# Gated feed-forward stage: source of the up-projection maxima and the dequantise step of the gated activations

A Trainium2 kernel in raw Bass, reviewed for correctness before it was run.

## The reference

~~~python
import numpy as np
import jax
import jax.numpy as jnp
def _softmax(x, axis=-1):
    return jax.nn.softmax(x, axis=axis)
def _gelu(x):
    return jax.nn.gelu(x, approximate=True)
def _silu(x):
    return jax.nn.silu(x)
def _sigmoid(x):
    return jax.nn.sigmoid(x)
def _layernorm(x, axis=-1, eps=1e-05):
    m = jnp.mean(x, axis=axis, keepdims=True)
    v = jnp.var(x, axis=axis, keepdims=True)
    return (x - m) / jnp.sqrt(v + eps)
def _scatter_add(tgt, idx, src, axis=0):
    return tgt.at[idx].add(src)
def _segment_sum(src, seg, n):
    return jax.ops.segment_sum(src, seg, n)
kernel_name = 'mk_perceiver_d1_seqx_r4_9c0083'
def setup_inputs(seed: int=0):
    np.random.seed(seed)
    _w = jnp.asarray
    def _rec_inputs():
        import jax
        import jax.numpy as jnp
        _rk = jax.random.key(seed)
        x = -0.0002928 + 1 * jax.random.normal(jax.random.fold_in(_rk, 1), (2, 256, 256), jnp.float32)
        _lenS = 256 - jax.random.randint(jax.random.fold_in(_rk, 7), (2,), 0, max(1, 256 // 4) + 1, jnp.int32)
        _lenS2 = 4096 - jax.random.randint(jax.random.fold_in(_rk, 8), (2,), 0, max(1, 4096 // 4) + 1, jnp.int32)
        _ctx_1024P = jax.random.normal(jax.random.fold_in(_rk, 11), (2, 16, 256), jnp.float32)
        _ctx_1024c = jax.random.dirichlet(jax.random.fold_in(_rk, 511), 0.3 * jnp.ones((16,), jnp.float32), (2, 4096))
        _ctx_1024t = jnp.einsum('bsk,bkd->bsd', _ctx_1024c, _ctx_1024P)
        _ctx_1024t = _ctx_1024t * jax.lax.rsqrt(jnp.mean(jnp.square(_ctx_1024t)) + 1e-12) * 0.953939
        ctx_1024 = 4.13588e-05 + 0.999923 * (_ctx_1024t + 0.3 * jax.random.normal(jax.random.fold_in(_rk, 611), (2, 4096, 256), jnp.float32))
        return (x, ctx_1024)
    x, ctx_1024 = _rec_inputs()
    def _L0_xattn_setup():
        import jax, jax.numpy as jnp
        import numpy as np
        HIDDEN = 256
        HEADS = 16
        HEAD_DIM = 64
        key = jax.random.key(seed)
        ks = jax.random.split(key, 7)
        B, Q, K = (2, 512, 1024)
        s = 1.0 / np.sqrt(HIDDEN)
        return {'query': jax.random.normal(ks[0], (B, Q, HIDDEN), dtype=jnp.float32), 'key': jax.random.normal(ks[1], (B, K, HIDDEN), dtype=jnp.float32), 'value': jax.random.normal(ks[2], (B, K, HIDDEN), dtype=jnp.float32), 'w_q': jax.random.normal(ks[3], (HIDDEN, HEADS * HEAD_DIM), dtype=jnp.float32) * s, 'w_k': jax.random.normal(ks[4], (HIDDEN, HEADS * HEAD_DIM), dtype=jnp.float32) * s, 'w_v': jax.random.normal(ks[5], (HIDDEN, HEADS * HEAD_DIM), dtype=jnp.float32) * s, 'w_o': jax.random.normal(ks[6], (HEADS * HEAD_DIM, HIDDEN), dtype=jnp.float32) * s}
    _L0_xattn_all = _L0_xattn_setup()
    _L0_xattn_in = {k: v for k, v in _L0_xattn_all.items() if k in ('w_q', 'w_k', 'w_v', 'w_o')}
    del _L0_xattn_all
    def _L0_attn_setup():
        import jax, jax.numpy as jnp
        import numpy as np
        D_MODEL = 256
        N_HEADS = 16
        DIM_HEAD = 64
        NUM_MEM_KV = 16
        INNER = N_HEADS * DIM_HEAD
        key = jax.random.key(seed)
        ks = jax.random.split(key, 8)
        s = 0.02
        x = jax.random.normal(ks[0], (2, 512, D_MODEL), dtype=jnp.float32)
        Wq = jax.random.normal(ks[1], (D_MODEL, INNER), dtype=jnp.float32) * s
        Wkv = jax.random.normal(ks[2], (D_MODEL, 2 * INNER), dtype=jnp.float32) * s
        Wo = jax.random.normal(ks[3], (INNER, D_MODEL), dtype=jnp.float32) * s
        pre_proj = jax.random.normal(ks[4], (N_HEADS, N_HEADS), dtype=jnp.float32)
        post_proj = jax.random.normal(ks[5], (N_HEADS, N_HEADS), dtype=jnp.float32)
        mem_k = jax.random.normal(ks[6], (N_HEADS, NUM_MEM_KV, DIM_HEAD), dtype=jnp.float32)
        mem_v = jax.random.normal(ks[7], (N_HEADS, NUM_MEM_KV, DIM_HEAD), dtype=jnp.float32)
        return {'x': x, 'Wq': Wq, 'Wkv': Wkv, 'Wo': Wo, 'pre_proj': pre_proj, 'post_proj': post_proj, 'mem_k': mem_k, 'mem_v': mem_v}
    _L0_attn_all = _L0_attn_setup()
    _L0_attn_in = {k: v for k, v in _L0_attn_all.items() if k in ('Wq', 'Wkv', 'Wo', 'pre_proj', 'post_proj', 'mem_k', 'mem_v')}
    del _L0_attn_all
    def _L0_ffn_setup():
        import jax, jax.numpy as jnp
        import numpy as np
        BLOCK = 32
        W_BITS = 4
        ACT_BITS = 16
        def act_qdq(x):
            qmax = 2.0 ** (ACT_BITS - 1) - 1.0
            scale = jnp.maximum(jnp.max(jnp.abs(x)) / qmax, 1e-12)
            return jnp.clip(jnp.round(x / scale), -qmax - 1.0, qmax) * scale
        def fixed_qdq_u16(x):
            scale = 1.0 / 65536.0
            return jnp.clip(jnp.round(x / scale), 0.0, 65535.0) * scale
        def lpbq_dequant(w):
            O, I = w.shape
            qmax = 2.0 ** (W_BITS - 1) - 1.0
            wb = w.reshape(O, I // BLOCK, BLOCK)
            s = jnp.maximum(jnp.max(jnp.abs(wb), axis=-1, keepdims=True) / qmax, 1e-12)
            wq = jnp.clip(jnp.round(wb / s), -qmax - 1.0, qmax) * s
            return wq.reshape(O, I)
        key = jax.random.key(seed)
        k1, k2, k3, k4 = jax.random.split(key, 4)
        B, S, H, I = (2, 1024, 256, 768)
        x = jax.random.normal(k1, (B, S, H), jnp.float32)
        w_gate = jax.random.normal(k2, (I, H), jnp.float32) * 0.02
        w_up = jax.random.normal(k3, (I, H), jnp.float32) * 0.02
        w_down = jax.random.normal(k4, (H, I), jnp.float32) * 0.02
        return {'x': x, 'w_gate': w_gate, 'w_up': w_up, 'w_down': w_down}
    _L0_ffn_all = _L0_ffn_setup()
    _L0_ffn_in = {k: v for k, v in _L0_ffn_all.items() if k in ('w_gate', 'w_up', 'w_down')}
    del _L0_ffn_all
    return {'x': x, 'ctx_1024': ctx_1024, 'L0_xattn_w_q': _L0_xattn_in['w_q'], 'L0_xattn_w_k': _L0_xattn_in['w_k'], 'L0_xattn_w_v': _L0_xattn_in['w_v'], 'L0_xattn_w_o': _L0_xattn_in['w_o'], 'L0_attn_Wq': _L0_attn_in['Wq'], 'L0_attn_Wkv': _L0_attn_in['Wkv'], 'L0_attn_Wo': _L0_attn_in['Wo'], 'L0_attn_pre_proj': _L0_attn_in['pre_proj'], 'L0_attn_post_proj': _L0_attn_in['post_proj'], 'L0_attn_mem_k': _L0_attn_in['mem_k'], 'L0_attn_mem_v': _L0_attn_in['mem_v'], 'L0_ffn_w_gate': _L0_ffn_in['w_gate'], 'L0_ffn_w_up': _L0_ffn_in['w_up'], 'L0_ffn_w_down': _L0_ffn_in['w_down']}
def reference(x, ctx_1024, L0_xattn_w_q, L0_xattn_w_k, L0_xattn_w_v, L0_xattn_w_o, L0_attn_Wq, L0_attn_Wkv, L0_attn_Wo, L0_attn_pre_proj, L0_attn_post_proj, L0_attn_mem_k, L0_attn_mem_v, L0_ffn_w_gate, L0_ffn_w_up, L0_ffn_w_down):
    import jax
    import jax.numpy as jnp
    def _L0_xattn_ref(query, key, value, w_q, w_k, w_v, w_o):
        import jax, jax.numpy as jnp
        import numpy as np
        HIDDEN = 256
        HEADS = 16
        HEAD_DIM = 64
        B, Q, _ = query.shape
        Kl = key.shape[1]
        scale = HEAD_DIM ** (-0.5)
        q = (query @ w_q).reshape(B, Q, HEADS, HEAD_DIM).transpose(0, 2, 1, 3)
        k = (key @ w_k).reshape(B, Kl, HEADS, HEAD_DIM).transpose(0, 2, 1, 3)
        v = (value @ w_v).reshape(B, Kl, HEADS, HEAD_DIM).transpose(0, 2, 1, 3)
        scores = jnp.einsum('bhqd,bhkd->bhqk', q, k) * scale
        attn = jax.nn.softmax(scores, axis=-1)
        out = jnp.einsum('bhqk,bhkd->bhqd', attn, v)
        out = out.transpose(0, 2, 1, 3).reshape(B, Q, HEADS * HEAD_DIM)
        return out @ w_o
    def _L0_attn_ref(x, Wq, Wkv, Wo, pre_proj, post_proj, mem_k, mem_v):
        import jax, jax.numpy as jnp
        import numpy as np
        D_MODEL = 256
        N_HEADS = 16
        DIM_HEAD = 64
        NUM_MEM_KV = 16
        INNER = N_HEADS * DIM_HEAD
        b, n, _ = x.shape
        scale = DIM_HEAD ** (-0.5)
        q = x @ Wq
        kv = x @ Wkv
        k, v = jnp.split(kv, 2, axis=-1)
        split_heads = lambda t: t.reshape(b, n, N_HEADS, DIM_HEAD).transpose(0, 2, 1, 3)
        q, k, v = (split_heads(q), split_heads(k), split_heads(v))
        mk = jnp.broadcast_to(mem_k[None], (b, N_HEADS, NUM_MEM_KV, DIM_HEAD))
        mv = jnp.broadcast_to(mem_v[None], (b, N_HEADS, NUM_MEM_KV, DIM_HEAD))
        k = jnp.concatenate([mk, k], axis=2)
        v = jnp.concatenate([mv, v], axis=2)
        dots = jnp.einsum('bhid,bhjd->bhij', q, k) * scale
        dots = jnp.einsum('bhij,hk->bkij', dots, pre_proj)
        i, j = (dots.shape[-2], dots.shape[-1])
        causal = jnp.triu(jnp.ones((i, j), dtype=bool), k=j - i + 1)
        mask_value = jnp.finfo(dots.dtype).min
        dots = jnp.where(causal[None, None], mask_value, dots)
        attn = jax.nn.softmax(dots, axis=-1)
        attn = jnp.einsum('bhij,hk->bkij', attn, post_proj)
        out = jnp.einsum('bhij,bhjd->bhid', attn, v)
        out = out.transpose(0, 2, 1, 3).reshape(b, n, INNER)
        return out @ Wo
    def _L0_ffn_ref(x, w_gate, w_up, w_down):
        import jax, jax.numpy as jnp
        import numpy as np
        BLOCK = 32
        W_BITS = 4
        ACT_BITS = 16
        def act_qdq(x):
            qmax = 2.0 ** (ACT_BITS - 1) - 1.0
            scale = jnp.maximum(jnp.max(jnp.abs(x)) / qmax, 1e-12)
            return jnp.clip(jnp.round(x / scale), -qmax - 1.0, qmax) * scale
        def fixed_qdq_u16(x):
            scale = 1.0 / 65536.0
            return jnp.clip(jnp.round(x / scale), 0.0, 65535.0) * scale
        def lpbq_dequant(w):
            O, I = w.shape
            qmax = 2.0 ** (W_BITS - 1) - 1.0
            wb = w.reshape(O, I // BLOCK, BLOCK)
            s = jnp.maximum(jnp.max(jnp.abs(wb), axis=-1, keepdims=True) / qmax, 1e-12)
            wq = jnp.clip(jnp.round(wb / s), -qmax - 1.0, qmax) * s
            return wq.reshape(O, I)
        x = act_qdq(x)
        up = act_qdq(x @ lpbq_dequant(w_up).T)
        gate = act_qdq(x @ lpbq_dequant(w_gate).T)
        sig = fixed_qdq_u16(jax.nn.sigmoid(gate))
        gate = act_qdq(gate * sig)
        o = act_qdq(gate * up)
        return o @ lpbq_dequant(w_down).T
    x = x + _L0_xattn_ref(_layernorm(x, axis=-1), ctx_1024, ctx_1024, L0_xattn_w_q, L0_xattn_w_k, L0_xattn_w_v, L0_xattn_w_o)
    x = x + _L0_attn_ref(_layernorm(x, axis=-1), L0_attn_Wq, L0_attn_Wkv, L0_attn_Wo, L0_attn_pre_proj, L0_attn_post_proj, L0_attn_mem_k, L0_attn_mem_v)
    x = x + _L0_ffn_ref(_layernorm(x, axis=-1), L0_ffn_w_gate, L0_ffn_w_up, L0_ffn_w_down)
    return x
_drawn_inputs = setup_inputs
def setup_inputs(seed=0):
    import zlib
    import numpy as np
    out = dict(_drawn_inputs(seed))
    spreads = {}
    factors = {'L0_ffn_w_gate': 2.694}
    for name, (base, spread) in spreads.items():
        noise = np.random.default_rng([zlib.crc32(name.encode()), seed]).standard_normal(out[name].shape)
        drawn = base * np.exp(spread * noise) if base else spread * noise
        out[name] = jnp.asarray(drawn.astype(out[name].dtype))
    for name, factor in factors.items():
        out[name] = (out[name] * factor).astype(out[name].dtype)
    return out
~~~

## The kernel before

This version passed the check below.

Parts that the change does not touch are left out, as marked.

~~~python
from contextlib import ExitStack
import concourse.bass as bass
from concourse import mybir
F32 = mybir.dt.float32
F32R = mybir.dt.float32r
ALU = mybir.AluOpType
ACT = mybir.ActivationFunctionType
X = mybir.AxisListType.X
P = 128
BATCH, SEQ, D = 2, 256, 256
CTX = 4096
HEADS, DH = 16, 64
INNER = HEADS * DH
TOK_TILES = BATCH * SEQ // P
QT = SEQ // P
DC = D // P
PAIRS = HEADS // 2
SCALE = DH ** -0.5
EPS = 1e-5
class Resources:
    def __init__(self, nc, stack):
        self.nc, self.stack = nc, stack
    def sbuf(self, name, shape, dtype=F32):
        return self.stack.enter_context(self.nc.sbuf_tensor(name, shape, dtype))
    def psum(self, name, shape, dtype=F32):
        return self.stack.enter_context(self.nc.psum_tensor(name, shape, dtype))
    def sem(self, name):
        return self.stack.enter_context(self.nc.semaphore(name))
# ... lines 29 to 31 left out
NORMALISED = 3 * TOK_TILES
def normalise_rows(dve, x, out, stats, moments, chain, inverse_std):
# ... lines 34 to 42 left out
    for t in range(TOK_TILES):
        dve.tensor_scalar(out[:, t, :], x[:, t, :], moments[:, t, 0:1], moments[:, t, 1:2],
                          ALU.subtract, ALU.mult).then_inc(chain, 1)
    assert n + TOK_TILES == NORMALISED
def invert_std(pool, moments, power, chain, inverse_std):
    pool.memset(power[:, :], -0.5).then_inc(inverse_std, 1)
    pool.wait_ge(chain, 2 * TOK_TILES)
    pool.tensor_scalar(moments[:, :, 1], moments[:, :, 1], EPS, None, ALU.add).then_inc(inverse_std, 1)
    pool.wait_ge(inverse_std, 2)
    pool.tensor_tensor(moments[:, :, 1], moments[:, :, 1], power[:, :], ALU.pow).then_inc(inverse_std, 1)
def cross_attention(nc, x, ctx_in, w_q, w_k, w_v, w_o, x_res, ident):
    CHUNK = 512
    STEPS = CTX // CHUNK
    KT = CHUNK // P
    LOAD = 4
    LOADS = CTX // P // LOAD
    HALF = CTX // P // 2
    PAIR = 2 * DH
    V_TILES = HALF // STEPS
    A, B = 0, 1
    with ExitStack() as stack:
# ... lines 64 to 101 left out
        SLOTS = 1 + len(more_rows)
# ... lines 103 to 168 left out
        def pair_after(it):
            return None if it + 1 == BATCH * PAIRS else (it + 1, (it + 1) // PAIRS, (it + 1) % PAIRS)
        def opened_before(it):
            return it % PAIRS > 0
# ... lines 173 to 179 left out
        def context_low(dve, n):
            keys = slice(n % LOADS * CHUNK, (n % LOADS + 1) * CHUNK)
            for c, bank in enumerate(context_banks(n)):
                dve.wait_ge(ctx_high, DC * n + c + 1)
                dve.tensor_tensor(ctxT_lo[:, c, keys], bank, ctxT_hi[:, c, keys].bitcast(F32), ALU.subtract
                                  ).then_inc(ctx_low, 1)
        def next_group(b, i, j):
            last_pair = isinstance(i, int) and i == PAIRS - 1 and b < BATCH - 1
            return (b + 1) * LOADS + j - 1 if last_pair and j > 0 else None
        def is_first(it):
            return isinstance(it, int) and it == 0
# ... lines 191 to 196 left out
        def _(sp):
# ... lines 198 to 204 left out
            for b in range(BATCH):
# ... lines 206 to 213 left out
                def body(it, b, i, parity):
# ... lines 215 to 220 left out
                    for j in range(1, STEPS, 2):
# ... lines 222 to 224 left out
                        sp.dma_start(k_ones[DH:P, B, keys].bitcast(F32), k_split[DH:P, B, keys].bitcast(F32)).then_inc(k_copied[B], 16)
                    if pair_after(it) is not None:
                        sp.wait_ge(w_low, it + 1)
                        sp.wait_ge(wq_copied, it + 1)
# ... lines 229 to 231 left out
        def _(pool):
# ... lines 233 to 242 left out
            def body(it, b, i, parity):
                pool.wait_ge(w_high, it + 1)
                pool.tensor_tensor(w_lo[:, :, :], w_raw[:, :, PAIR:], w_hi[:, :, :].bitcast(F32),
                                   ALU.subtract).then_inc(w_low, 1)
                pool.wait_ge(w_low, it + 1)
                for j in range(STEPS):
# ... lines 249 to 251 left out
                    pool.tensor_tensor(k_split[DH:P, A, keys], keys_staged[j % 2][0:DH], k_split[0:DH, A, keys].bitcast(F32),
                                       ALU.subtract).then_inc(k_low[A], 1)
                    pool.tensor_tensor(k_split[0:DH, B, keys], keys_staged[j % 2][DH:P], k_split[DH:P, B, keys].bitcast(F32),
                                       ALU.subtract).then_inc(k_low[B], 1)
                for h in (A, B):
                    pool.wait_ge(k_low[h], STEPS * (it + 1))
# ... lines 258 to 261 left out
        def _(act):
# ... lines 263 to 279 left out
            def body(it, b, i, parity):
# ... lines 281 to 285 left out
                for j in range(STEPS + 1):
                    if j < STEPS:
# ... lines 288 to 298 left out
                        act.activation(keys_staged[j % 2], ps[:, :], ACT.Copy).then_inc(k_staged, 1)
                    if j < STEPS and values_behind(i, j) is not None:
                        copy_v(b, i, parity, values_behind(i, j))
                for j in values_left(i):
# ... lines 303 to 305 left out
                for j in range(STEPS):
# ... lines 307 to 315 left out
                    if j == 0:
                        copy_v(b, i, parity, STEPS - 1)
                    if j == 3 and pair_after(it) is not None:
                        split_weights(*pair_after(it))
                    if next_group(b, i, j) is not None:
                        context_high(act, next_group(b, i, j))
                if next_group(b, i, STEPS) is not None:
                    context_high(act, next_group(b, i, STEPS))
            for b in range(BATCH):
# ... lines 325 to 332 left out
        def _(dve):
            dve.wait_ge(x_loaded, 16)
            normalise_rows(dve, x_res, xn, stats, moments, norm_chain, inverse_std)
            def divide(before):
# ... lines 337 to 339 left out
                wait_past(dve, y_made, before)
                dve.tensor_tensor(outT[:, :], out_ps[:, SEQ:2 * SEQ], recip, ALU.mult).then_inc(outT_ready, 1)
            def add_output(before, b):
                dve.wait_ge(y_made, before + 1)
# ... lines 344 to 346 left out
            def body(it, b, i, parity):
                def low_queries():
                    dve.wait_ge(q_high, 4 * it + 4)
                    dve.tensor_tensor(q_low_max[0:DH, A, :], v_ps[0:DH, 0:SEQ], q_twice[0:DH, A, :].bitcast(F32),
                                      ALU.subtract).then_inc(q_low, 1)
                    dve.tensor_tensor(q_low_max[DH:P, B, :], v_ps[DH:P, 0:SEQ], q_twice[DH:P, B, :].bitcast(F32),
                                      ALU.subtract).then_inc(q_low, 1)
                low_queries()
                for j in range(STEPS):
# ... lines 356 to 365 left out
                dve.wait_ge(max_chain, 2 * it + 1)
                dve.tensor_scalar(neg_max[:, :, 0:P:DH], row_max[:, :, :], -1.0, None, ALU.mult
                                  ).then_inc(max_chain, 1)
                dve.wait_ge(maxT_made, it + 1)
                dve.tensor_copy(q_low_max[0:DH, B, :], k_ps[0][0:DH, 0:SEQ]).then_inc(max_ready, 1)
                for j in range(STEPS):
                    for h in (A, B):
# ... lines 373 to 376 left out
                        else:
                            dve.wait_ge(sum_done, n - 1)
                            dve.tensor_tensor(prob_sum[:, h, :], prob_sum[:, h, :], probs[:, j % 2, h, :], ALU.add
                                              ).then_inc(sum_done, 1)
                    if next_group(b, i, j) is not None:
                        context_low(dve, next_group(b, i, j))
                dve.wait_ge(sum_done, 2 * STEPS * (it + 1))
# ... lines 384 to 387 left out
                dve.tensor_tensor(prob_sum[:, :, 0:SEQ], prob_sum[:, :, 0:SEQ], prob_sum[:, :, SEQ:2 * SEQ],
                                  ALU.add).then_inc(fold_done, 1)
                if next_group(b, i, STEPS) is not None:
                    context_low(dve, next_group(b, i, STEPS))
            for b in range(BATCH):
# ... lines 393 to 402 left out
        def _(pe):
# ... lines 404 to 430 left out
            def project_k(it, j):
                passes = passes_of()
                for n, (w, s, c) in enumerate(passes):
                    last = mm(k_ps[j % 2][:, :], w[:, c, 0:PAIR], s[:, c, j * CHUNK:(j + 1) * CHUNK],
                              start=(n == 0), stop=(n == len(passes) - 1))
                last.then_inc(k_made, 1)
            def project_v(it, b, i, parity, j):
# ... lines 438 to 440 left out
                for (m, half, for_next), t in todo:
# ... lines 442 to 449 left out
                    for n, (w, s, c) in enumerate(passes):
                        last = mm(v_bank(m)[:, t * 2 * PAIR:t * 2 * PAIR + width], s[:, c, tile * P:(tile + 1) * P],
                                  w[:, c, PAIR:PAIR + width], start=(n == 0), stop=(n == len(passes) - 1))
                    if t == V_TILES - 1:
                        last.then_inc(v_made, 1)
# ... lines 455 to 479 left out
            def product_with_v(it, b, i, parity, j):
                if j == 0:
                    pe.wait_ge(v_copied, v_before(b, i) + len(v_pieces(b, i, parity, 0)) * STEPS)
                pe.wait_ge(exp_done, 2 * (STEPS * it + j) + 2)
                for t in range(KT):
# ... lines 485 to 512 left out
            def body(it, b, i, parity):
                if not opened_before(it):
                    open_pair(it, b, i)
                for j in range(2, STEPS):
# ... lines 517 to 525 left out
                    if j == 4 and it > 0:
                        project_output(it - 1)
                    if values_behind(i, j) is not None:
                        project_v(it, b, i, parity, values_behind(i, j))
                scores_for_max(it, STEPS - 2)
# ... lines 531 to 541 left out
                for h in (A, B):
                    pe.wait_ge(k_copied[h], 8 * STEPS * (it + 1))
                group = 2 if ring_of(b, i) == len(score_ring) else 1
                for first in range(0, STEPS, group):
                    for j in range(first, first + group):
                        for h in (A, B):
                            scores_by_keys(it, b, i, j, h)
                    for j in range(max(first - 1, 0), first + group - 1):
                        product_with_v(it, b, i, parity, j)
                    if next_group(b, i, first) is not None:
                        transpose_context(next_group(b, i, first))
                if pair_after(it) is not None and opened_before(it + 1):
                    open_pair(*pair_after(it))
                product_with_v(it, b, i, parity, STEPS - 1)
                if next_group(b, i, STEPS) is not None:
                    transpose_context(next_group(b, i, STEPS))
            for b in range(BATCH):
# ... lines 559 to 569 left out
MEM = 16
KEYS = MEM + SEQ
ROWS = P // HEADS
GPS = 2
STEP_ROWS = GPS * ROWS
SA_STEPS = SEQ // STEP_ROWS + 1
STEP_ALL = BATCH * SA_STEPS
MIX_RING = 3
LAG = 3
RING = LAG + 1
KT = 2
NEAR = MEM + P
SECOND = P - MEM
LOW = -3.0e38
FF = 768
FC = FF // P
BLOCK = 32
NB = FF * D // P // BLOCK
W_MAX = 2.0 ** 3 - 1.0
ROUND = 1.5 * 2.0 ** 23
TINY = 1e-12
WT_BANKS = FF * D // P // 512
GATE, UP, DOWN = range(3)
W_OPS = 9
W_PARTS = 6
# ... lines 595 to 597 left out
def quantise_weight(dve, part, w, scales, chain, done):
# ... lines 599 to 605 left out
    elif part == 2:
        dve.wait_ge(chain, done + 2)
        dve.scalar_tensor_tensor(top, bottom, -1.0, top, ALU.mult, ALU.max).then_inc(chain, 1)
        dve.wait_ge(chain, done + 3)
        dve.tensor_scalar(scale, top, 1.0 / W_MAX, TINY, ALU.mult, ALU.max).then_inc(chain, 1)
        dve.wait_ge(chain, done + 4)
        dve.reciprocal(inverse, scale).then_inc(chain, 1)
    elif part == 3:
        dve.wait_ge(chain, done + 5)
        dve.tensor_tensor(w, w, inverse.unsqueeze(2).to_broadcast(blocks), ALU.mult).then_inc(chain, 1)
    elif part == 4:
        dve.wait_ge(chain, done + 6)
        dve.tensor_scalar(w, w, ROUND, ROUND, ALU.add, ALU.subtract).then_inc(chain, 1)
        dve.wait_ge(chain, done + 7)
        dve.tensor_scalar(w, w, W_MAX, -W_MAX - 1.0, ALU.min, ALU.max).then_inc(chain, 1)
    else:
        dve.wait_ge(chain, done + 8)
        dve.tensor_tensor(w, w, scale.unsqueeze(2).to_broadcast(blocks), ALU.mult).then_inc(chain, 1)
def transpose_weight(pe, w, row_tiles, k, out, ident):
    width = FF * D // P // row_tiles
    c, t = k // row_tiles, k % row_tiles
    return pe.transpose(out, w[:, t * width + c * P:t * width + (c + 1) * P], ident[:, :])
def self_attention(nc, w_q, w_kv, w_o, pre_proj, post_proj, mem_k, mem_v, w_gate, w_up, w_down, hidden_wT,
                   downT, x_res, ident):
    with ExitStack() as stack:
# ... lines 631 to 683 left out
        hidden_chain = r.sem("hidden_chain")
        hidden_made = r.sem("hidden_made2")
        hidden_copied = r.sem("hidden_copied2")
        down_in = r.sem("down_in")
# ... lines 688 to 724 left out
        Q, K, V, V_LAST = range(4)
        projections = ([(kind, n) for n in range(PAIRS) for kind in (Q, K)] +
                       [(V, n) for n in range(2 * BATCH * KT)] + [(V_LAST, n) for n in range(2)])
        NQK = 2 * PAIRS
        NPROJ = len(projections)
        ALL_REGROUPED = 16 * HEADS
# ... lines 731 to 734 left out
        def hidden_at(n):
            return n // 2 if n > 0 and n % 2 == 1 and n // 2 < 2 * WT_BANKS else None
        def mix_bank(n):
            return bank[4 + n % MIX_RING]
# ... lines 739 to 747 left out
        def mixed_view(n, place, at):
            i, count = groups_of(n)[0] * ROWS - at, len(groups_of(n))
            return place[:, :, i:i + count * ROWS].rearrange("p k (g r) -> p g k r", r=ROWS)
        def post_view(n, rows, at):
            count = len(groups_of(n))
            return post_bank(n)[0:rows, at:at + count * P].rearrange("p (g k r) -> p g k r", g=count, k=HEADS)
        def copies_until(n):
# ... lines 755 to 768 left out
        FAR_AT = SA_STEPS // 2
        FIRST_PRODUCT = SA_STEPS + LAG
        OUT_AT = FIRST_PRODUCT + 2
        QUANTISE_AT = SA_STEPS + 1
        DOWN_AT = QUANTISE_AT + W_PARTS + 1
        def down_at(n):
            return (n - DOWN_AT) // 2 if n >= DOWN_AT and (n - DOWN_AT) % 2 == 0 and n < DOWN_AT + 2 * WT_BANKS else None
        def send_dots(eng, b, pair, t):
            for h in (2 * pair, 2 * pair + 1):
# ... lines 778 to 781 left out
        def _(sp):
# ... lines 783 to 798 left out
            for b in range(BATCH):
                sp.dma_start(v_sb[0:MEM, b, 0, :].rearrange("p (h d) -> p h d", h=HEADS),
                             mem_v.rearrange("h m d -> m h d")).then_inc(memv_in, 16)
            sp.wait_ge(hidden_made, 2 * WT_BANKS)
            load_ffn_weight(sp, down_w, w_down, down_in)
            sp.wait_ge(far_made, PAIRS)
# ... lines 805 to 810 left out
        def _(pool):
# ... lines 812 to 829 left out
            for n in range(STEP_ALL):
                count = len(groups_of(n))
                pool.wait_ge(inv_done, n + 1)
                if n >= RING:
                    pool.wait_ge(post_made, n - RING + 1)
                pool.tensor_tensor(kron_scaled[:, n % RING, 0:count, :],
                                   kron[:, 1, :, :].rearrange("p k r -> p (k r)").unsqueeze(1).to_broadcast([P, count, P]),
                                   inv_total[:, n % RING, 0:count].unsqueeze(2).to_broadcast([P, count, P]), ALU.mult
                                   ).then_inc(kron_done, 1)
        def copy_projection(copy, n):
# ... lines 840 to 873 left out
        def _(act):
# ... lines 875 to 884 left out
            def exponentials(n):
                keys = keys_of(n)
                count = len(groups_of(n))
                act.wait_ge(neg_done, n + 1)
                if n >= RING:
# ... lines 890 to 912 left out
            for n in range(STEP_ALL + LAG):
# ... lines 914 to 917 left out
                m = hidden_at(n - 1)
                if m is not None:
                    act.wait_ge(hidden_made, m + 1)
                    copy(hidden_wT[:, m // WT_BANKS, m % WT_BANKS * 512:(m % WT_BANKS + 1) * 512], bank[2]
                         ).then_inc(hidden_copied, 1)
                second_dots(act, scaled_copy, n, 0)
                m = down_at(n - 1)
                if m is not None:
                    act.wait_ge(down_made, m + 1)
                    copy(downT[:, 2 * m:2 * m + 2, :].rearrange("p c d -> p (c d)"), bank[0]).then_inc(down_copied, 1)
# ... lines 928 to 936 left out
        def _(dve):
# ... lines 938 to 951 left out
            def kronecker():
                dve.wait_ge(kron_chain, 2)
                for n in range(2):
                    dve.tensor_tensor(kron[:, n, :, :], rep[:, n, :].unsqueeze(2).to_broadcast([P, HEADS, ROWS]),
                                      same_row[:, :].unsqueeze(1).to_broadcast([P, HEADS, ROWS]), ALU.mult
                                      ).then_inc(kron_chain, 1)
                dve.wait_ge(consts, 3 + GPS * STEP_ROWS)
                dve.tensor_tensor(weighted[:, :], same_row[:, :], columns[:, 0, 0:ROWS], ALU.mult).then_inc(kron_chain, 1)
                dve.wait_ge(kron_chain, 5)
                dve.tensor_reduce(row_of[:, :], weighted[:, :], X, ALU.add).then_inc(kron_chain, 1)
                dve.wait_ge(kron_chain, 6)
                dve.tensor_scalar(causal[:, :, :], columns[:, :, :], row_of[:, 0:1], LOW, ALU.is_gt, ALU.mult
                                  ).then_inc(kron_chain, 1)
                dve.wait_ge(kron_chain, 7)
# ... lines 966 to 974 left out
            def scaled_copy(out, src):
                return dve.tensor_scalar(out, src, SCALE, None, ALU.mult)
            def maximum(n):
                keys, groups = keys_of(n), groups_of(n)
                count = len(groups)
                dve.wait_ge(mix_made, n + 1)
                place = mix_bank(n)[:, 0:count * keys].rearrange("p (g c) -> p g c", g=count)
# ... lines 982 to 986 left out
            def invert(n):
                count = len(groups_of(n))
                dve.wait_ge(exp_done, n + 1)
                dve.reciprocal(inv_total[:, n % RING, 0:count], total[:, n % RING, 0:count]).then_inc(inv_done, 1)
# ... lines 991 to 1030 left out
        def _(pe):
# ... lines 1032 to 1104 left out
            def mix(n):
# ... lines 1106 to 1110 left out
                if n >= MIX_RING:
                    pe.wait_ge(exp_done, n - MIX_RING + 1)
                first, count = groups[0] % (P // ROWS), len(groups)
                mm(mix_bank(n)[:, 0:count * keys].rearrange("p (g c) -> p g c", g=count),
                   kron[:, 0, :, :].rearrange("p k r -> p (k r)"), grouped[b][t][:, first:first + count, 0:keys],
                   start=True, stop=True).then_inc(mix_made, 1)
            def post(n):
                keys, count = keys_of(n), len(groups_of(n))
                pe.wait_ge(kron_done, n + 1)
                if n >= 2:
# ... lines 1121 to 1130 left out
            def transpose_hidden(m):
# ... lines 1132 to 1134 left out
                for k in range(4):
                    last = transpose_weight(pe, hidden_w[w], FC, at * 4 + k, bank[2][:, k * P:(k + 1) * P], ident)
                last.then_inc(hidden_made, 1)
            def product_with_v(b, pair):
                n = b * PAIRS + pair
# ... lines 1140 to 1144 left out
                for m, (at, v, mixed) in enumerate(parts):
                    for half in range(2):
                        k = 2 * pair + half
                        last = mm(bank[n % 2][half * DH:(half + 1) * DH, at:SEQ], v[:, k * DH:(k + 1) * DH], mixed[:, k, :],
                                  start=(m == 0), stop=(m == len(parts) - 1))
                last.then_inc(out_made, 1)
            def all_products(b):
# ... lines 1152 to 1190 left out
            for n in range(STEP_ALL + LAG):
# ... lines 1192 to 1195 left out
                if n >= LAG:
                    post(n - LAG)
                if hidden_at(n) is not None:
                    transpose_hidden(hidden_at(n))
                if n < PAIRS:
                    near_dots(n)
                if FAR_AT <= n < FAR_AT + PAIRS:
                    far_dots(n - FAR_AT)
                if down_at(n) is not None:
                    transpose_down(down_at(n))
                if OUT_AT <= n < OUT_AT + 2 * 4:
                    output(0, n - OUT_AT)
            all_products(1)
            for part in range(2 * 4):
                output(1, part)
def gated_ffn(nc, hidden_wT, downT, x_res, out, ident):
    A_MAX = 2.0 ** 15 - 1.0
    U_STEPS = 65536.0
    N = BATCH * SEQ
    TOP, BOTH, SCL, INV = FC, FC + 1, FC + 2, FC + 3
    with ExitStack() as stack:
        r = Resources(nc, stack)
        xn = r.sbuf("xn3", [P, TOK_TILES, D])
        xqT = r.sbuf("xqT", [P, DC, N])
        stats = r.sbuf("stats3", [P, TOK_TILES, 6])
        moments = r.sbuf("moments3", [P, TOK_TILES, 2])
        power = r.sbuf("power3", [P, TOK_TILES])
        gate = r.sbuf("gate", [P, FC, N])
        up = r.sbuf("up", [P, FC, N])
        sig = r.sbuf("sig", [P, FC, N])
        limits = r.sbuf("limits", [P, 5, FC + 4])
        round_bias = r.sbuf("round_bias", [P, 1])
        warm = r.sbuf("warm", [P, 1])
        bank = [r.psum(f"ffn_bank{n}", [P, 512]) for n in range(8)]
        norm_chain = r.sem("norm_chain3")
        inverse_std = r.sem("inverse_std3")
        bias_ready = r.sem("bias_ready")
        top_read = r.sem("top_read")
        top_found = r.sem("top_found")
        peak = r.sem("peak")
        scaled = r.sem("scaled")
        xT_made = r.sem("xT_made3")
        x_first = r.sem("x_first")
        x_rounded = r.sem("x_rounded")
        hidden_made = r.sem("hidden_made")
        up_copied = r.sem("up_copied")
        up_first = r.sem("up_first")
        up_rounded = r.sem("up_rounded")
        gate_first = r.sem("gate_first")
        gate_rounded = r.sem("gate_rounded")
        sig_made = r.sem("sig_made")
        sig_scaled = r.sem("sig_scaled")
        sig_whole = r.sem("sig_whole")
        gated = r.sem("gated")
        gated_first = r.sem("gated_first")
        gated_rounded = r.sem("gated_rounded")
        product = r.sem("product")
        product_first = r.sem("product_first")
        product_rounded = r.sem("product_rounded")
        y_made = r.sem("y_made3")
        y_added = r.sem("y_added3")
        stored = r.sem("stored")
        INPUT, GATES, UPS, GATED, PRODUCT = range(5)
        def inverse_of(which):
            return limits[:, which, INV:INV + 1]
        def scale_of(which):
            return limits[:, which, SCL:SCL + 1]
        def scale_ready(which):
            return 2 * which + 2
        def up_bank(c):
            return bank[(FC + c) % len(bank)]
        def of_tokens(t):
            return sig[:, :, t * P:(t + 1) * P]
        block = stack.enter_context(nc.Block())
        @block.sync
        def _(sp):
            for t in range(TOK_TILES):
                sp.wait_ge(y_added, t + 1)
                sp.dma_start(out.rearrange("b (t p) d -> p (b t) d", p=P)[:, t, :], x_res[:, t, :]).then_inc(stored, 16)
            sp.wait_ge(stored, 16 * TOK_TILES)
        @block.gpsimd
        def _(pool):
            def largest(which):
                pool.wait_ge(top_found, which + 1)
                pool.partition_all_reduce(limits[:, which, BOTH:BOTH + 1], limits[:, which, TOP:TOP + 1], P,
                                          bass.bass_isa.ReduceOp.max).then_inc(peak, 1)
            pool.memset(round_bias[:, :], ROUND).then_inc(bias_ready, 1)
            invert_std(pool, moments, power, norm_chain, inverse_std)
            largest(INPUT)
            largest(GATES)
            largest(UPS)
            largest(GATED)
            largest(PRODUCT)
        @block.scalar
        def _(act):
            def first_pass(which, out, src, done):
                act.activation(out, src, ACT.Identity, bias=round_bias[:, 0:1], scale=inverse_of(which)
                               ).then_inc(done, 1)
            def copy_up(c):
                act.wait_ge(hidden_made, FC + c + 1)
                act.activation(up[:, c, :], up_bank(c)[:, :], ACT.Copy).then_inc(up_copied, 1)
            act.wait_ge(bias_ready, 1)
            act.activation(warm[:, :], round_bias[:, :], ACT.Sigmoid)
            act.wait_ge(scaled, scale_ready(INPUT))
            for c in range(DC):
                act.wait_ge(xT_made, c + 1)
                first_pass(INPUT, xqT[:, c, :], bank[6 + c][:, :], x_first)
            act.wait_ge(scaled, scale_ready(GATES))
            for c in range(FC):
                first_pass(GATES, gate[:, c, :], bank[c][:, :], gate_first)
            for c in range(FC):
                act.wait_ge(gate_rounded, c + 1)
                act.activation(sig[:, c, :], gate[:, c, :], ACT.Sigmoid).then_inc(sig_made, 1)
                act.wait_ge(sig_made, c + 1)
                act.activation(sig[:, c, :], sig[:, c, :], ACT.Identity, bias=round_bias[:, 0:1], scale=U_STEPS
                               ).then_inc(sig_scaled, 1)
                copy_up(c)
            act.wait_ge(scaled, scale_ready(UPS))
            first_pass(UPS, up[:, 0, :], up[:, 0, :], up_first)
            act.wait_ge(scaled, scale_ready(GATED))
            for c in range(1, FC):
                first_pass(GATED, sig[:, c, :], sig[:, c, :], gated_first)
                first_pass(UPS, up[:, c, :], up[:, c, :], up_first)
            act.wait_ge(scaled, scale_ready(PRODUCT))
            for t in range(1, TOK_TILES):
                first_pass(PRODUCT, of_tokens(t), of_tokens(t), product_first)
        @block.vector
        def _(dve):
            def largest(which, c, src):
                dve.tensor_reduce(limits[:, which, c:c + 1], src, X, ALU.max, apply_absolute_value=True
                                  ).then_inc(top_read, 1)
            def top(which, read):
                dve.wait_ge(top_read, read)
                dve.tensor_reduce(limits[:, which, TOP:TOP + 1], limits[:, which, 0:FC], X, ALU.max).then_inc(top_found, 1)
            def find_scale(which):
                a = limits[:, which, :]
                dve.wait_ge(peak, which + 1)
                dve.tensor_scalar(a[:, SCL:SCL + 1], a[:, BOTH:BOTH + 1], 1.0 / A_MAX, TINY, ALU.mult, ALU.max
                                  ).then_inc(scaled, 1)
                dve.wait_ge(scaled, 2 * which + 1)
                dve.reciprocal(a[:, INV:INV + 1], a[:, SCL:SCL + 1]).then_inc(scaled, 1)
            def second_pass(which, t, done):
                dve.tensor_scalar(t, t, ROUND, scale_of(which), ALU.subtract, ALU.mult).then_inc(done, 1)
            def largest_up(c):
                dve.wait_ge(up_copied, c + 1)
                largest(UPS, c, up[:, c, :])
            normalise_rows(dve, x_res, xn, stats, moments, norm_chain, inverse_std)
            dve.wait_ge(norm_chain, NORMALISED)
            dve.tensor_reduce(limits[:, INPUT, TOP:TOP + 1], xn[:, :, :].rearrange("p t d -> p (t d)"), X, ALU.max,
                              apply_absolute_value=True).then_inc(top_found, 1)
            find_scale(INPUT)
            for c in range(DC):
                dve.wait_ge(x_first, c + 1)
                second_pass(INPUT, xqT[:, c, :], x_rounded)
            for c in range(FC):
                dve.wait_ge(hidden_made, c + 1)
                largest(GATES, c, bank[c][:, :])
            top(GATES, FC)
            find_scale(GATES)
            for c in range(FC):
                dve.wait_ge(gate_first, c + 1)
                second_pass(GATES, gate[:, c, :], gate_rounded)
            for c in range(FC):
                dve.wait_ge(sig_scaled, c + 1)
                dve.tensor_scalar(sig[:, c, :], sig[:, c, :], ROUND, U_STEPS - 1.0, ALU.subtract, ALU.min
                                  ).then_inc(sig_whole, 1)
                if c > 0:
                    largest_up(c - 1)
                dve.wait_ge(sig_whole, c + 1)
                dve.scalar_tensor_tensor(sig[:, c, :], sig[:, c, :], 1.0 / U_STEPS, gate[:, c, :], ALU.mult, ALU.mult
                                         ).then_inc(gated, 1)
                if c > 0:
                    dve.wait_ge(gated, c)
                    largest(GATED, c - 1, sig[:, c - 1, :])
            largest_up(FC - 1)
            dve.wait_ge(gated, FC)
            largest(GATED, FC - 1, sig[:, FC - 1, :])
            top(UPS, 3 * FC)
            top(GATED, 3 * FC)
            find_scale(UPS)
            find_scale(GATED)
            dve.wait_ge(scaled, scale_ready(GATED))
            dve.tensor_scalar(sig[:, 0, :], sig[:, 0, :], inverse_of(GATED), ROUND, ALU.mult, ALU.add).then_inc(gated, 1)
            dve.wait_ge(gated, FC + 1)
            second_pass(GATED, sig[:, 0, :], gated)
            dve.wait_ge(gated, FC + 2)
            for c in range(FC):
                if c > 0:
                    dve.wait_ge(gated_first, c)
                    second_pass(GATED, sig[:, c, :], gated_rounded)
                dve.wait_ge(up_first, c + 1)
                second_pass(UPS, up[:, c, :], up_rounded)
                if c > 0:
                    dve.wait_ge(product, c)
                    largest(PRODUCT, c - 1, sig[:, c - 1, :])
                    dve.wait_ge(gated_rounded, c)
                dve.wait_ge(up_rounded, c + 1)
                dve.tensor_tensor(sig[:, c, :], sig[:, c, :], up[:, c, :], ALU.mult).then_inc(product, 1)
            dve.wait_ge(product, FC)
            largest(PRODUCT, FC - 1, sig[:, FC - 1, :])
            top(PRODUCT, 4 * FC)
            find_scale(PRODUCT)
            dve.wait_ge(scaled, scale_ready(PRODUCT))
            t = of_tokens(0)
            dve.tensor_scalar(t, t, inverse_of(PRODUCT), ROUND, ALU.mult, ALU.add).then_inc(product, 1)
            dve.wait_ge(product, FC + 1)
            second_pass(PRODUCT, t, product_rounded)
            for t in range(1, TOK_TILES):
                dve.wait_ge(product_first, t)
                second_pass(PRODUCT, of_tokens(t), product_rounded)
            for t in range(TOK_TILES):
                dve.wait_ge(y_made, t + 1)
                dve.tensor_tensor(x_res[:, t, :], x_res[:, t, :], bank[t][:, 0:D], ALU.add).then_inc(y_added, 1)
        @block.tensor
        def _(pe):
            mm = pe.matmul
            pe.wait_ge(norm_chain, NORMALISED)
            for c in range(DC):
                for t in range(TOK_TILES):
                    last = pe.transpose(bank[6 + c][:, t * P:(t + 1) * P], xn[:, t, c * P:(c + 1) * P], ident[:, :])
                last.then_inc(xT_made, 1)
            pe.wait_ge(x_rounded, DC)
            for n in range(2 * FC):
                if n >= len(bank):
                    pe.wait_ge(gate_first, n - len(bank) + 1)
                w = hidden_wT[:, n // FC, :].rearrange("p (c f) -> p c f", c=DC)
                for c in range(DC):
                    last = mm((bank[n] if n < FC else up_bank(n - FC))[:, :], w[:, c, n % FC * P:(n % FC + 1) * P],
                              xqT[:, c, :], start=(c == 0), stop=(c == DC - 1))
                last.then_inc(hidden_made, 1)
            pe.wait_ge(up_copied, FC)
            for t in range(TOK_TILES):
                pe.wait_ge(product_rounded, t + 1)
                for c in range(FC):
                    last = mm(bank[t][:, 0:D], sig[:, c, t * P:(t + 1) * P], downT[:, c, :],
                              start=(c == 0), stop=(c == FC - 1))
                last.then_inc(y_made, 1)
def load_identity(nc, ident):
    with ExitStack() as stack:
        r = Resources(nc, stack)
        cleared = r.sem("cleared")
        block = stack.enter_context(nc.Block())
        @block.gpsimd
        def _(pool):
            pool.memset(ident[:, :], 0.0).then_inc(cleared, 1)
            pool.wait_ge(cleared, 1)
            pool.affine_select(out=ident[:, :], in_=ident[:, :], compare_op=ALU.not_equal, fill=1.0, base=0,
                               pattern=[[-1, P]], channel_multiplier=1).then_inc(cleared, 1)
            pool.wait_ge(cleared, 2)
# ... lines 1445 to 1457 left out
_INS = ['x', 'ctx_1024', 'L0_xattn_w_q', 'L0_xattn_w_k', 'L0_xattn_w_v', 'L0_xattn_w_o', 'L0_attn_Wq',
        'L0_attn_Wkv', 'L0_attn_Wo', 'L0_attn_pre_proj', 'L0_attn_post_proj', 'L0_attn_mem_k', 'L0_attn_mem_v',
        'L0_ffn_w_gate', 'L0_ffn_w_up', 'L0_ffn_w_down']
_OUTS = [((2, 256, 256), 'float32')]
def kernel(**inputs):
# ... lines 1463 to 1468 left out
    for name in _INS:
        a = _np.ascontiguousarray(inputs[name])
        arrays[f"in_{name}_dram"] = a
        args.append(nc.dram_tensor(f"in_{name}_dram", a.shape, _mybir.dt.from_np(a.dtype), kind="ExternalInput").ap())
    for i, (shape, dtype) in enumerate(_OUTS):
        dt = _mybir.dt.from_np(_np.dtype(dtype))
        args.append(nc.dram_tensor(f"out_{i}_dram", shape, dt, kind="ExternalOutput").ap())
    perceiver_layer(nc, *args)
    r = _run(nc, [arrays], core_ids=[0])
    got = tuple(r.results[0][f"out_{i}_dram"] for i in range(len(_OUTS)))
    return got[0]
~~~

## The change

The change shortens the vector engine's work in the quantised feed-forward stage. The maxima of the first two up-projection chunks are taken straight from the two PSUM banks that the gate chunks do not occupy, so they need not wait for the scalar engine's copies. The separate dequantise pass over the gated activations goes away: the product is formed from the rounded integers with `(sig - ROUND) * up`. The missing gate scale is then folded into the product's maximum and into its inverse scale, two one-column operations that a new semaphore `unscaled` orders.

~~~diff
--- before.py
+++ after.py
@@ -1247,15 +1247,16 @@
         sig_scaled = r.sem("sig_scaled")
         sig_whole = r.sem("sig_whole")
         gated = r.sem("gated")
         gated_first = r.sem("gated_first")
-        gated_rounded = r.sem("gated_rounded")
+        unscaled = r.sem("unscaled")
         product = r.sem("product")
         product_first = r.sem("product_first")
         product_rounded = r.sem("product_rounded")
         y_made = r.sem("y_made3")
         y_added = r.sem("y_added3")
         stored = r.sem("stored")
+        FREE = len(bank) - FC
         INPUT, GATES, UPS, GATED, PRODUCT = range(5)
         def inverse_of(which):
             return limits[:, which, INV:INV + 1]
         def scale_of(which):
@@ -1315,9 +1316,9 @@
             act.wait_ge(scaled, scale_ready(GATED))
             for c in range(1, FC):
                 first_pass(GATED, sig[:, c, :], sig[:, c, :], gated_first)
                 first_pass(UPS, up[:, c, :], up[:, c, :], up_first)
-            act.wait_ge(scaled, scale_ready(PRODUCT))
+            act.wait_ge(unscaled, 2)
             for t in range(1, TOK_TILES):
                 first_pass(PRODUCT, of_tokens(t), of_tokens(t), product_first)
         @block.vector
         def _(dve):
@@ -1354,13 +1355,16 @@
             find_scale(GATES)
             for c in range(FC):
                 dve.wait_ge(gate_first, c + 1)
                 second_pass(GATES, gate[:, c, :], gate_rounded)
+            for c in range(FREE):
+                dve.wait_ge(hidden_made, FC + c + 1)
+                largest(UPS, c, up_bank(c)[:, :])
             for c in range(FC):
                 dve.wait_ge(sig_scaled, c + 1)
                 dve.tensor_scalar(sig[:, c, :], sig[:, c, :], ROUND, U_STEPS - 1.0, ALU.subtract, ALU.min
                                   ).then_inc(sig_whole, 1)
-                if c > 0:
+                if c > FREE:
                     largest_up(c - 1)
                 dve.wait_ge(sig_whole, c + 1)
                 dve.scalar_tensor_tensor(sig[:, c, :], sig[:, c, :], 1.0 / U_STEPS, gate[:, c, :], ALU.mult, ALU.mult
                                          ).then_inc(gated, 1)
@@ -1376,27 +1380,29 @@
             find_scale(GATED)
             dve.wait_ge(scaled, scale_ready(GATED))
             dve.tensor_scalar(sig[:, 0, :], sig[:, 0, :], inverse_of(GATED), ROUND, ALU.mult, ALU.add).then_inc(gated, 1)
             dve.wait_ge(gated, FC + 1)
-            second_pass(GATED, sig[:, 0, :], gated)
-            dve.wait_ge(gated, FC + 2)
             for c in range(FC):
-                if c > 0:
-                    dve.wait_ge(gated_first, c)
-                    second_pass(GATED, sig[:, c, :], gated_rounded)
                 dve.wait_ge(up_first, c + 1)
                 second_pass(UPS, up[:, c, :], up_rounded)
                 if c > 0:
                     dve.wait_ge(product, c)
                     largest(PRODUCT, c - 1, sig[:, c - 1, :])
-                    dve.wait_ge(gated_rounded, c)
+                    dve.wait_ge(gated_first, c)
                 dve.wait_ge(up_rounded, c + 1)
-                dve.tensor_tensor(sig[:, c, :], sig[:, c, :], up[:, c, :], ALU.mult).then_inc(product, 1)
+                dve.scalar_tensor_tensor(sig[:, c, :], sig[:, c, :], ROUND, up[:, c, :], ALU.subtract, ALU.mult
+                                         ).then_inc(product, 1)
             dve.wait_ge(product, FC)
             largest(PRODUCT, FC - 1, sig[:, FC - 1, :])
             top(PRODUCT, 4 * FC)
+            a = limits[:, PRODUCT, :]
+            dve.wait_ge(peak, PRODUCT + 1)
+            dve.tensor_scalar(a[:, BOTH:BOTH + 1], a[:, BOTH:BOTH + 1], scale_of(GATED), None, ALU.mult).then_inc(unscaled, 1)
+            dve.wait_ge(unscaled, 1)
             find_scale(PRODUCT)
             dve.wait_ge(scaled, scale_ready(PRODUCT))
+            dve.tensor_scalar(a[:, INV:INV + 1], a[:, INV:INV + 1], scale_of(GATED), None, ALU.mult).then_inc(unscaled, 1)
+            dve.wait_ge(unscaled, 2)
             t = of_tokens(0)
             dve.tensor_scalar(t, t, inverse_of(PRODUCT), ROUND, ALU.mult, ALU.add).then_inc(product, 1)
             dve.wait_ge(product, FC + 1)
             second_pass(PRODUCT, t, product_rounded)
~~~

## The check

The check is the build for the chip, then a run in the instruction-level simulator with its race detector on. The run must end, and the outputs must be finite and agree with the reference within bounds. The ways it can end:

A. it passes
B. a data race: two accesses to the same memory (SBUF, PSUM or DRAM) that nothing orders, a PSUM bank conflict among them
C. a semaphore race: a wait that different increments can meet, or an increment or clear that is not ordered with a wait and can change what the wait sees
D. deadlock or hang: instructions wait on each other for ever, whether the build finds the cycle, the simulator stops, or the run times out
E. NaN or inf turns up in an output or on the way
F. wrong values: finite, but they differ from the reference by more than the check allows
G. a read of memory that was never written or still holds another tile's data, or an access out of bounds
H. the build refuses the kernel: no space, an operand or instruction that the hardware rules do not allow, or a check of the builder such as low-precision accumulation
I. the chip stops the program with an error

## The review, before the run

**Two engines reading banks 6 and 7 (highest risk).** `FREE = len(bank) - FC` is 8 - 6 = 2, and `up_bank(0)`, `up_bank(1)` are banks 6 and 7. VectorE now reads them in `largest(UPS, c, up_bank(c)[:, :])` after `hidden_made` reaches 7 and 8. ScalarE reads the same banks in `copy_up(c)` after the same counts. No semaphore orders the two reads.

Neither read changes data, and PE does not write banks 6 or 7 again: n = 8..11 and the four output tiles use banks 0..3. By bytes there is no race. The Trainium skill's page "PSUM — Partial Sum Buffer" does say that two engines reading one bank and quadrant at once collide on the chip.

In time, after the sixth `gate_first`, VectorE has one `second_pass` (about 0.35 us) and then the bank 6 reduce (about 0.65 us). ScalarE first runs a sigmoid and an Identity pass (about 0.6 + 0.7 us) before `copy_up(0)`. The reads miss each other by a few tenths of a microsecond, and bank 7 by more. Only a detector that counts unordered reads of one bank would object.

**ScalarE reading back its own copies.** `first_pass(UPS, up[:, 0, :], ...)` needs `copy_up(0)` to have landed, and VectorE no longer waits for `up_copied` at chunks 0 and 1. `largest_up(5)` still waits for `up_copied >= 6`. `top(UPS, 3 * FC)` and `find_scale(UPS)` follow it, and ScalarE waits for `scale_ready(UPS)`. The chain is closed for all six chunks.

**`top_read`.** GATES gives 6. UPS gives 2 in the new loop, chunks 2, 3, 4 at c = 3, 4, 5 (`c > FREE`), and chunk 5 after the loop: 6, with none repeated or missed. GATED gives 6, so 18 meets `3 * FC`. PRODUCT brings 24, which meets `4 * FC`.

**`gated`.** Six increments come from the loop and one from the chunk 0 first pass. The wait is `FC + 1` = 7, and the dropped wait for 8 went with its increment. `gated_rounded` has no remaining use.

**`gated_first`.** ScalarE increments it for c = 1..5. VectorE waits for c before it reads `sig[:, c, :]`, which is exactly that chunk. Chunk 0 is covered by `gated >= 7`.

**`product`.** There are six increments, then a seventh for token tile 0; the waits for c, FC and FC + 1 match. `up_rounded >= c + 1` still precedes the read of `up[:, c, :]`.

**`unscaled` and `scaled`.** VectorE waits for `peak >= 5`, scales BOTH (`unscaled` 1), and waits. `find_scale(PRODUCT)` then takes `scaled` to 9 and 10. After `scale_ready(PRODUCT)` = 10 it scales INV (`unscaled` 2), and waits. ScalarE now waits for `unscaled >= 2`, so it cannot see the unscaled INV. That wait also follows every product and maximum, so the `sig` tiles are final. SCL stays untouched after `scaled` 10.

**Deadlock.** `hidden_made` 7 and 8 come from n = 6 and 7, which wait for nothing after `x_rounded`. VectorE has issued every `gate_rounded` increment before the new loop.

**Numerics.** `sig` holds ROUND + q with |q| <= 32767, so `sig - ROUND` is exact. With s the gate scale, SCL = max|q·up|·s / A_MAX, and the scaled INV is s / SCL. The rounding argument is therefore q·up·s / SCL, as before. Only the place of an fp32 rounding moves, so an occasional 16-bit step may flip. TINY still clips the true scale.

**Operands.** `scalar_tensor_tensor` with an immediate, `tensor_scalar` with a pointer scalar, a second scalar of None, and the absolute maximum from PSUM all have precedents in this kernel. All `limits` columns read here are written first.

The place deserving least trust is the unordered pair of reads of bank 6.

Chances: A 0.69, B 0.22, C 0.02, D 0.01, E 0.01, F 0.03, G 0.01, H 0.01, I 0.00.

Forecast: A.

## The result

The version failed with a data race.

~~~text
PsumBankConflict: PSUM bank conflict (core 0): Activation READ(ffn_bank6) and the earlier DVE READ(ffn_bank6) both use PSUM bank 6, partitions 0-31, and nothing orders them: the earlier instruction is DVE instruction #964 and engine Activation is only synchronized with DVE instructions through #958. Two engines may not access one 2048-byte PSUM bank within the same 32-partition quadrant at the same time, reads included and whether or not their bytes overlap (here partitions 0-127 on DVE and 0-127 on Activation): the bank is one single-ported RAM per partition and the hardware does not arbitrate. On trn2 the NEFF runs to completion and NRT reports TRAINIUM_NC_ERROR_TYPE_PSUM_COLLISION (NRT_EXEC_COMPLETED_WITH_ERR, code 1004), a colliding read can return corrupted data and a colliding Activation or DVE write is mostly dropped; measured for every pairing of a PE write, an Activation read or write and a DVE read or write in one block, clean across quadrants and across banks. Order the two with a semaphore wait, or put them on different banks. (neuron-cc's scheduler fences such pairs, in a pass concourse does not run; Tile serializes the accesses to each PSUM bank.)
Prior Instruction I-14491 : DVE TensorReduce wait:S[hidden_made]>=7 out=[dt.float32@limits_set+20:[[50, 128], [1, 1]]] in=[dt.float32@ffn_bank6_set:[[512, 128], [1, 512]]] op=AluOpType.max axis=AxisListType.X apply_absolute_value=True  update:S[top_read]++1
Current Instruction I-14386 : ACT Activation wait:S[hidden_made]>=7 out=[dt.float32@up_set:[[3072, 128], [1, 512]]] in=[dt.float32@ffn_bank6_set:[[512, 128], [1, 512]], 0, 1, 0] func=ActivationFunctionType.Copy  update:S[up_copied]++1
~~~

## The repair

A later version passed the same check. Against the failing version:

~~~diff
--- before.py
+++ after.py
@@ -1288,18 +1288,20 @@
             largest(GATED)
             largest(PRODUCT)
         @block.scalar
         def _(act):
             def first_pass(which, out, src, done):
                 act.activation(out, src, ACT.Identity, bias=round_bias[:, 0:1], scale=inverse_of(which)
                                ).then_inc(done, 1)
             def copy_up(c):
                 act.wait_ge(hidden_made, FC + c + 1)
+                if c < FREE:
+                    act.wait_ge(top_read, FC + c + 1)
                 act.activation(up[:, c, :], up_bank(c)[:, :], ACT.Copy).then_inc(up_copied, 1)
             act.wait_ge(bias_ready, 1)
             act.activation(warm[:, :], round_bias[:, :], ACT.Sigmoid)
             act.wait_ge(scaled, scale_ready(INPUT))
             for c in range(DC):
                 act.wait_ge(xT_made, c + 1)
                 first_pass(INPUT, xqT[:, c, :], bank[6 + c][:, :], x_first)
             act.wait_ge(scaled, scale_ready(GATES))
             for c in range(FC):
~~~

## Why

**The fault.** The change adds a loop on VectorE that reads two PSUM banks:

`for c in range(FREE): dve.wait_ge(hidden_made, FC + c + 1); largest(UPS, c, up_bank(c)[:, :])`

`up_bank(c)` is `bank[(FC + c) % len(bank)]`, so c = 0 and c = 1 give banks 6 and 7. ScalarE still reads those banks in `copy_up(c)`, after `act.wait_ge(hidden_made, FC + c + 1)`. Both readers wait for the same increments, which come from PE. That orders each reader after the matmuls and leaves the two readers unordered against each other.

Before the change, VectorE took the maximum of the SBUF copy: `largest_up` waited for `up_copied` and read `up[:, c, :]`. In this stage `bank[6]` and `bank[7]` then had no VectorE reader.

**The message, located.** Both instructions belong to chunk 0. The reduce writes `limits_set+20`; `limits` has rows of `FC + 4` = 10 columns and UPS is 2, so 20 is column 0 of UPS. The Activation writes the start of `up_set` and reads `ffn_bank6`, with the wait `S[hidden_made]>=7` = FC + 0 + 1.

The numbers also fit. ScalarE's last wait on VectorE before `copy_up(0)` is `act.wait_ge(gate_rounded, c + 1)` with c = 0, met by the first `second_pass(GATES, ...)`. VectorE issues six of those and then the bank 6 reduce. If that first pass is #958, the sixth is #963 and the reduce is #964, as the message has it. PE supplies no indirect order, since between `x_rounded` and its up-projection matmuls into banks 6 and 7 it waits for nothing. VectorE's later wait for `sig_scaled` comes behind the reduce.

The unordered pair is therefore a read against a read. The checker counts it because each bank is one single-ported RAM per partition. It judges by order; the message does not say that the two overlapped in simulated time.

**The repair.** Two lines in `copy_up` remove it:

`if c < FREE:` and `act.wait_ge(top_read, FC + c + 1)`.

Only VectorE's `largest` increments `top_read`. The six GATES reduces bring it to 6, the bank 6 reduce to 7 and the bank 7 reduce to 8. So `copy_up(0)` waits for 7 and `copy_up(1)` for 8: exactly the reduce of its own bank. Nothing else can supply those counts, because VectorE's next increment of `top_read` comes after both.

No cycle arises. In VectorE's code the two reduces stand before its first wait for `sig_scaled`. All they need from ScalarE is the two `x_first` and the six `gate_first`, issued before its first `copy_up`.

This is a cure. The two accesses are now ordered by a completion increment, whatever the timing. Chunks 2 to 5 need no such wait, since their banks are read for UPS by ScalarE alone. The repair diff contains nothing else, and the repaired version passed.

**What is not settled.** The run stopped at bank 6. By reading, bank 7 had the same fault: of VectorE's work, `copy_up(1)` was ordered only behind what `gate_rounded >= 2` covers. That was not run separately. The cost of the new wait on ScalarE was not measured.

## On a chip

It can do harm: the Trainium skill's page "PSUM — Partial Sum Buffer" states that ScalarE and VectorE reads of one bank and quadrant that coincide raise `PSUM_COLLISION`, end with status 1004 and can return wrong data, reads against reads included. The harm needs the two reads to overlap in time, and nothing shown says whether they would: the review's estimate of a few tenths of a microsecond between them was not run, and no code enforces such a gap.

## The review in hindsight

The review named the cause and chose another letter. Its first paragraph holds the failing pair, the banks and the sentence "No semaphore orders the two reads." The second paragraph even cites the rule that makes the pair illegal.

The step that went wrong follows: "The reads miss each other by a few tenths of a microsecond, and bank 7 by more. Only a detector that counts unordered reads of one bank would object." An estimate of durations was set against a missing order, and the detector was assumed to be of the milder kind. The check was stated to run with its race detector on, and letter B to include a PSUM bank conflict among accesses "that nothing orders". "By bytes there is no race" was beside the point, because the page the review cites makes bank and quadrant the unit and counts reads against reads.

The code and the statement of the check settled it without a run. Before `copy_up(0)`, ScalarE's latest wait on VectorE is `gate_rounded >= 1`, and the reduce is six instructions after the one that meets it. With no edge there, B should have led. The counts for `top_read`, `gated`, `gated_first`, `product` and `unscaled` are consistent with the repaired version, which passed with their increments unchanged and one wait on `top_read` added.

## What to carry to other kernels

When a change moves a read from an SBUF copy back to the PSUM bank it was copied from, list every engine that now touches the bank, and for each two accesses by different engines, two readers included, look for a semaphore order that covers those very accesses; a wait between the same engines on an earlier instruction, as `gate_rounded` was here, does not. Two waits on the same producer's count order neither consumer against the other. An estimated time gap does not replace that wait: this check asks for an order, and the chip does not arbitrate.
